# A change to a kernel

A Trainium2 kernel in raw Bass. Each change is traced through the code before it is run; then its result is given, and at the end why.

## The inputs

The reference program's inputs, by name, type and shape:

~~~text
L0_attn_x: float32 [8, 512, 128]
L0_attn_norm_w: float32 [128]
L0_attn_in_proj_w: float32 [772, 128]
L0_attn_conv_w: float32 [256, 1, 4]
L0_attn_conv_b: float32 [256]
L0_attn_A_log: float32 [4]
L0_attn_D: float32 [4]
L0_attn_dt_bias: float32 [4]
L0_attn_out_proj_w: float32 [128, 256]
L0_ffn_Wg: float32 [8, 128]
L0_ffn_W1: float32 [8, 512, 128]
L0_ffn_b1: float32 [8, 512]
L0_ffn_Wo: float32 [128, 256]
L0_ffn_bo: float32 [128]
L1_attn_ln_w: float32 [128]
L1_attn_ln_b: float32 [128]
L1_attn_Wh: float32 [128, 512]
L1_attn_bh: float32 [512]
L1_attn_Wqk: float32 [128, 128]
L1_attn_bqk: float32 [128]
L1_attn_qk_w: float32 [4, 128]
L1_attn_qk_b: float32 [4, 128]
L1_attn_rel_table: float32 [32]
L1_attn_Wout: float32 [256, 128]
L1_attn_bout: float32 [128]
L1_ffn_w_gate: int32 [384, 128]
L1_ffn_w_up: int32 [384, 128]
L1_ffn_w_down: int32 [128, 384]
~~~

## The kernel

This version passes the check below. Parts that the changes do not touch are left out, as marked.

~~~python
import concourse.bass as bass
from concourse import mybir
from contextlib import ExitStack
ALU = mybir.AluOpType
ACT = mybir.ActivationFunctionType
AX = mybir.AxisListType
F32 = mybir.dt.float32
F32R = mybir.dt.float32r
BF16 = mybir.dt.bfloat16
I32 = mybir.dt.int32
U32 = mybir.dt.uint32
P = 128
SEQS, TOK = 8, 512
CH = TOK // P
NT = SEQS * CH
HEADS, HD = 4, 64
INNER = HEADS * HD
EXPERTS, HID = 8, 256
# ... lines 19 to 24 left out
GCAP = tuple(n * TOK for n in GSEQS)
GTILES = tuple(2 * n // P + EXPERTS - 1 for n in GCAP)
GFIRST = (0, GTILES[0])
SLOTS = sum(GTILES)
# ... lines 29 to 37 left out
def build(nc, x_in, vectors, rows, in_wT, W1T, b1, squares, W4, b4, Wff, out):
    ctx = ExitStack()
    with ctx:
# ... lines 41 to 50 left out
        def bank(b):
            return ps[:, b, :]
        ident = sb("ident", [P, P])
# ... lines 54 to 60 left out
        far4 = sb("far4", [P, HEADS, P], BF16)
# ... lines 62 to 71 left out
        w_dt = sb("w_dt", [P, 2, HEADS], F32R)
# ... lines 73 to 98 left out
        z_cols, near, before = w_in[:, 0:TOK], w_in[:, TOK:TOK + P], w_in[:, TOK + P:TOK + 2 * P]
# ... lines 100 to 138 left out
        g_rows = [nc.dram_tensor(f"g_rows{g}", [GTILES[g] * P, HID], F32, kind="Internal").ap() for g in range(2)]
# ... lines 140 to 144 left out
        NC = NT * HEADS
        dt_t, ecum_t, etail_t, dec_t = (sb(n, [P, SEQS, CH, HEADS]) for n in ("dt_t", "ecum_t", "etail_t", "dec_t"))
        expA = sb("expA", [P, HEADS])
        parts = sb("parts", [P, NT, P], BF16)
        headrows = sb("headrows", [P, HEADS, P], BF16)
        headrows_neg = sb("headrows_neg", [P, HEADS, P], BF16)
# ... lines 151 to 171 left out
        dtx = sb("dtx", [P, 2, INNER])
        wdtx = sb("wdtx", [P, INNER])
        spare = Zr[2][:].rearrange("p c d -> p (c d)")
        cparts = [a.bitcast(BF16).rearrange("p (q n) -> p q n", q=3) for a in (wdtx[:, 0:3 * HALF // 2], spare[:, 0:3 * HALF // 2])]
        Edec = sb("Edec", [P, 2, HEADS, P])
# ... lines 177 to 229 left out
        G_made, T_made, D_made, E_made, M_made, dtx_made, btok_made, wdtx_made = (
            sem("A_" + n) for n in ("G", "T", "D", "E", "M", "dtx", "btok", "wdtx"))
        Y_made, y1_made, y_made, S_made, sd_made, st_made, YT_made, yf_made, yg_made, out_made = (
# ... lines 233 to 241 left out
        slotT_made, slot_hi, slot_lo, h_made, tanh_made, g_made = (
# ... lines 243 to 271 left out
        QUADS = [(g, q) for g in range(2) for q in range((GTILES[g] + 3) // 4)]
        def quad_tiles(g, q):
            return range(4 * q, min(4 * q + 4, GTILES[g]))
        def quad_loads(n):
            return 16 * sum(len(quad_tiles(*QUADS[m])) for m in range(n % AHEAD, n + 1, AHEAD))
        def quad_end(n):
            g, q = QUADS[n]
            return GFIRST[g] + quad_tiles(g, q)[-1] + 1
        PAIRS = (max(GTILES) + 1) // 2
# ... lines 281 to 295 left out
            if i < 3:
                engine.wait_ge(resB_tile, (i + 1) * CH)
            else:
                engine.wait_ge(resB_made, i - 2)
        def z_ring(stage, i):
# ... lines 301 to 309 stand in the diff
        FIRST_Z = (2, 5)
        MOE_BANKS = (2, 7)
# ... lines 312 to 318 stand in the diff
                sp.dma_start(X[:].rearrange("p (j two) c d -> p j (two c) d", two=2)[:, j],
                             x_pairs[j].rearrange("(c p) d -> p c d", p=P)).then_inc(x_loaded, 16)
            def w1_pair(j):
                sp.dma_start(w1.rearrange("p (j two) n -> p j two n", two=2)[:, j],
                             w1_pairs[j].rearrange("e p n -> p e n")).then_inc(w1_loaded, 16)
# ... lines 324 to 332 left out
            for dst, src in ((columns[:], vectors), (w_in[:], in_wT), (shared[:], rows.to_broadcast([P, 296])),
# ... lines 334 to 353 left out
            def decay_rows(b):
# ... lines 355 to 359 left out
                sp.dma_start(parts[0:3 * HEADS, b * NT // 2:(b + 1) * NT // 2, :],
                             parts_scratch[half].rearrange("(t r n) -> r t n", r=3 * HEADS, n=P)).then_inc(rows_moved[b], 16)
            decay_rows(0)
            for g in range(2):
                for first in range(0, GROWS[g], CLEAR):
                    sp.dma_start(z_rows[g][first:first + CLEAR, :].rearrange("(p r) d -> p r d", p=P),
                                 zero[:].unsqueeze(1).to_broadcast([P, CLEAR // P, P])).then_inc(cleared[g], 16)
# ... lines 367 to 372 left out
            def load_quad(n):
                g, q = QUADS[n]
# ... lines 375 to 387 left out
            for n, (g, q) in enumerate(QUADS):
                if n + AHEAD < len(QUADS):
                    if QUADS[n + AHEAD] == (1, 0):
# ... lines 391 to 401 left out
        def _(pool):
            pool.memset(ident[:], 0.0).then_inc(set_g, 1)
# ... lines 404 to 409 left out
            pool.affine_select(out=ident[:], in_=ident[:], compare_op=ALU.not_equal, fill=1.0, base=0,
# ... lines 411 to 418 left out
            pool.tensor_copy(identb[:], ident[:]).then_inc(consts, 1)
# ... lines 420 to 425 left out
            def power(stage, i):
                n = stage * SEQS + i
                k = 2 if stage == 2 else 1
                pool.wait_ge(zvar_made, n - SEQS + 1)
                pool.wait_ge(z_made, n * CH)
                pool.tensor_tensor(rstds[:, 0:k], vars_t[:, 0:k], mhalf[:, 0:k], ALU.pow).then_inc(zpow_made, 1)
            def res_power(stage, i):
                pool.wait_ge(rvar_made, RES_AT[stage, i] + 1)
                pool.tensor_tensor(rtemp[:, 0] if stage == 2 else res_rstd[:, i], rvar[:], mhalf[:, 0], ALU.pow)\
                    .then_inc(rpow_made, 1)
            def scatter(i, c):
                if c == 0 and i in (0, SPLIT):
                    pool.wait_ge(cleared[group(i)], 16 * (GROWS[group(i)] // CLEAR))
                pool.wait_ge(dest_made, i + 1)
                pool.wait_ge(z_made, (SEQS + i) * CH + c + 1)
                for k in range(2):
                    pool.indirect_dma_start(z_rows[group(i)], bass.IndirectOffsetOnAxis(ap=dest[:, i, k, c:c + 1], axis=0),
                                            Zr[i % 4][:, c], None).then_inc(scattered[i % 4], 16)
            def gather(t):
                i, c = divmod(t, CH)
                if t in (0, SPLIT * CH):
                    pool.wait_ge(back_made, group(i) + 1)
                    for k in range(4):
                        pool.wait_ge(slot_stored[k], 16 * (PAIRS // 4) * (group(i) + 1))
                if t >= CH:
                    pool.wait_ge(acc_made, t - CH + 1)
                for k in range(2):
                    pool.indirect_dma_start(got[:, c, k], None, g_rows[group(i)],
                                            bass.IndirectOffsetOnAxis(ap=back[:, i, k, c:c + 1], axis=0))\
                        .then_inc(gathered[c], 16)
            def gate(step, place):
                for i, at in gate_at(step):
                    if place == 0 and at == 2:
                        res_power(1, i)
                    if place == 0 and at == 4:
                        power(1, i)
                if place == 1:
                    for i, c in SCATTER_AT.get(step, ()):
                        scatter(i, c)
# ... lines 465 to 480 left out
            for k in sorted(set(BUCKETS[16:])):
                first, many = BUCKETS.index(k), BUCKETS.count(k)
                pool.tensor_scalar(shifted[:, first:first + many], table[:, k:k + 1].to_broadcast([GROUP, many]),
# ... lines 484 to 499 left out
            pool.affine_select(out=headrows[:], in_=headrows[:], compare_op=ALU.is_ge, fill=0.0, base=0,
                               pattern=[[-3, HEADS], [0, P]], channel_multiplier=1).then_inc(set_g, 1)
            power0(6)
            pool.affine_select(out=far4[:], in_=far4[:], compare_op=ALU.is_ge, fill=FAR, base=0,
                               pattern=[[0, HEADS], [1, P]], channel_multiplier=-1).then_inc(set_g, 1)
            power0(7)
            pool.wait_ge(set_g, 12)
            pool.affine_select(out=headrows[:], in_=headrows[:], compare_op=ALU.is_ge, fill=0.0, base=2,
                               pattern=[[3, HEADS], [0, P]], channel_multiplier=-1).then_inc(set_g, 1)
# ... lines 509 to 515 left out
            def late_dt(part):
# ... lines 517 to 526 left out
                if part == 3:
# ... lines 528 to 532 left out
                    step(pool.tensor_tensor(m[:, 7].rearrange("p (t h) -> p t h", h=HEADS),
                                            dt.rearrange("p (t h) -> p t h", h=HEADS),
                                            expA[:].unsqueeze(1).to_broadcast([P, NT // 2, HEADS]), ALU.mult))
                    assert steps_p[0] == 19
            pool.wait_ge(consts, 11)
            pool.affine_select(out=upto[:], in_=upto[:], compare_op=ALU.is_ge, fill=0.0, base=0,
                               pattern=[[1, EXPERTS], [-1, EXPERTS]], channel_multiplier=0).then_inc(consts, 1)
            pool.affine_select(out=earlier[:], in_=onesb[:], compare_op=ALU.is_ge, fill=0.0, base=-1,
                               pattern=[[1, P]], channel_multiplier=-1).then_inc(consts, 1)
            pool.wait_ge(set_g, 14)
            pool.wait_ge(consts, 13)
# ... lines 544 to 556 stand in the diff
                else:
                    pool.wait_ge(conv2_made, i * 3 + k - 1)
                pool.wait_ge(taps_made, i * 3 + k)
                pool.tensor_tensor(u[:, 1, k:], u[:, 1, k:], taps[k - 1][:, 0:TOK - k], ALU.add).then_inc(conv2_made, 1)
# ... lines 561 to 574 stand in the diff
                    gateA(i * CH + c - 1, (c + 3) % CH, par if c > 0 else 1 - par)
                if c == 1 and not last:
                    convA(i + 1, 2)
                    convA(i + 1, 3)
                gate(i * CH + c, 1)
# ... lines 580 to 582 left out
                pool.wait_ge(yf_made, 2 * t + 2)
                pool.wait_ge(gz_made, 2 * (t // CH) + 2)
                pool.tensor_tensor(yf[:, c % 2], yf[:, c % 2], gz[par][:, :, cols(c)], ALU.mult).then_inc(yg_made, 1)
            def stageA(i, par, first=False, last=False):
                for c in range(CH):
# ... lines 588 to 594 stand in the diff
                               pattern=[[1, P]], channel_multiplier=-1).then_inc(fillers, 1)
            stageA(1, 1)
            for n, (lo, w, hi) in enumerate(((w4_lo, w4s, w4_hi), (wff_lo, wff, wff_hi))):
                pool.wait_ge(set_a, n + 3)
                pool.tensor_tensor(lo[:], w[:], hi[:].bitcast(F32), ALU.subtract).then_inc(wlo_made, 1)
# ... lines 600 to 618 stand in the diff
                j = i + 2
                if i + 4 < SEQS:
                    gather((i + 4) * CH)
                    gather((i + 4) * CH + 1)
                power(2 + j // SEQS, j % SEQS)
                if i + 4 < SEQS:
                    gather((i + 4) * CH + 2)
                    gather((i + 4) * CH + 3)
                if i + 3 < SEQS:
                    res_power(2, i + 3)
                if i > 0:
                    res_power(3, i - 1)
                pool.wait_ge(cz_made, (i + 1) * CH)
                pool.tensor_tensor(z1[:], z1[:], bout_rows[:].unsqueeze(1).to_broadcast([P, CH, P]), ALU.add)\
# ... lines 633 to 635 left out
            power(3, 2)
            res_power(3, SEQS - 1)
# ... lines 638 to 640 left out
            def stageD(i, first=0, last=False):
                if not last and first < 2:
                    power(3, i + 2)
                if first < 1:
                    lastD(i - 2)
                if first < 2:
                    res_power(4, i - 1)
            for i in range(SEQS):
                stageD(i, first=max(2 - i, 0), last=i >= SEQS - 2)
            res_power(4, SEQS - 1)
            lastD(SEQS - 2)
        @block.scalar
        def _(act):
# ... lines 654 to 658 left out
            def z(stage, i, tiles=range(CH)):
                n = stage * SEQS + i
                if tiles[0] == 0:
# ... lines 662 to 667 left out
                    elif stage == 2 and i < 2:
# ... lines 669 to 684 left out
            def gate(step, place):
                for i, at in gate_at(step):
                    if place == 0 and at in (5, 6):
                        z(1, i, range(2 * at - 10, 2 * at - 8))
                    if place == 0 and at == 7:
                        act.wait_ge(z_cols_T, i + 1)
                        act.wait_ge(logits_made, i)
                        act.activation(z_cols, bank(7), ACT.Copy).then_inc(z_cols_made, 1)
# ... lines 693 to 698 left out
            for k in range(2):
                act.activation(one_hot[k], ident[0:EXPERTS, 4 * k:4 * k + 4].unsqueeze(2).to_broadcast([EXPERTS, 4, P]), ACT.Copy)\
# ... lines 701 to 712 left out
            def cum_exp(b):
                part = slice(b * SEQS // 2, (b + 1) * SEQS // 2)
                act.wait_ge(cum_copied, 2 * b + 2)
                for dst, src in ((ecum_t, sm[b][:, 3]), (etail_t, sm[b][:, 4]), (dec_t, (cum_all(0), sm[1][:, 2])[b])):
# ... lines 717 to 751 left out
            def bcA(i, n, par):
# ... lines 753 to 756 left out
                elif not isinstance(i, int) or i > 0:
# ... lines 758 to 764 left out
            def decayA(i, c):
                if c < CH - 1:
                    act.wait_ge(T_made, i * CH + c + 1)
                    if i * 3 + c > 1:
                        act.wait_ge(S_made, i * 3 + c - 1)
# ... lines 770 to 773 left out
            def stepA(i, c, par, first=False, last=False):
                if c < CH - 1:
                    decayA(i, c + 1)
                gate(i * CH + c, 0)
                if c == 0:
# ... lines 779 to 782 left out
                    act.wait_ge(S_made, i * 3 + 1)
# ... lines 784 to 828 left out
            def slot_tanh(n):
                act.wait_ge(h_made, n + 1)
                if n >= 4:
                    act.wait_ge(g_made, n - 3)
# ... lines 833 to 842 left out
            def store_pair(g, j, many):
                r = ring(g, j)
                act.wait_ge(g_made, GFIRST[g] + j + many)
# ... lines 846 to 848 left out
            for n, (g, q) in enumerate(QUADS):
                for j in quad_tiles(g, q):
                    if j == 4:
                        weights_exp(g)
                    if g == 0 and 0 < j and j % 2 == 0 and NT + j // 2 - 1 < GATE_END:
                        gate(NT + j // 2 - 1, 0)
                    slot_tanh(GFIRST[g] + j)
                    if j % 2 == 0 and j > 0:
# ... lines 857 to 867 stand in the diff
            def siluC(i, par, n):
                act.wait_ge(cproj_made, i * 5 + PROJ_AT[n] + 1)
                if n == 0:
                    act.wait_ge(var_made, i * 4)
                    act.activation(qkf[:], bank(2), ACT.Silu).then_inc(cact_made, 1)
                elif n in (1, 4):
# ... lines 874 to 964 left out
        def _(dve):
# ... lines 966 to 969 left out
            def stats(stage, i):
                bn_stats(stage, i)
                bn_aggr(stage, i)
# ... lines 973 to 988 left out
            def bn_stats(stage, i):
                n = stage * SEQS + i
                dve.wait_ge(mv_made, n * CH)
                if stage > 0:
                    dve.wait_ge(x_new, n - SEQS + 1)
                for c in range(CH):
                    dve.bn_stats(stats_t[:, c], X[:, i, c]).then_inc(stats_made, 1)
            def bn_aggr(stage, i):
                n = stage * SEQS + i
                dve.wait_ge(stats_made, (n + 1) * CH)
                dve.wait_ge(scale_made, n)
                for c in range(CH):
                    dve.bn_aggr(mv[:, c], stats_t[:, c]).then_inc(mv_made, 1)
                if stage > 0:
                    dve.wait_ge(mv_made, (n + 1) * CH)
                    dve.wait_ge(zpow_made, n - SEQS)
                    ins = dve.tensor_scalar(vars_t[:, 0], mv[:, :, 1], LN_EPS, None, ALU.add)
                    if stage == 2:
                        ins = dve.tensor_scalar(vars_t[:, 1], mv[:, :, 1], 1.0 + LN_EPS, LN_EPS * LN_EPS, ALU.mult, ALU.add)
                    ins.then_inc(zvar_made, 1)
            def x_add(stage, i):
                n = RES_AT[stage, i]
                dve.wait_ge(rpow_made, n + 1)
                if stage == 2:
                    ln_op(dve.tensor_tensor(res_rstd[:, i], rtemp[:, 0], weight[:, i], ALU.mult))
                    dve.wait_ge(ln_step, steps_ln[0])
                for c in range(CH):
                    ins = dve.scalar_tensor_tensor(X[:, i, c], RES[:, i, c], res_rstd[:, i, c:c + 1], X[:, i, c],
                                                   ALU.mult, ALU.add)
                ins.then_inc(x_new, 1)
                constant(stage, i)
# ... lines 1020 to 1032 left out
            def rstats(stage, i):
                rbn_stats(stage, i)
                rbn_aggr(stage, i)
            def rbn_stats(stage, i):
                n = RES_AT[stage, i]
                dve.wait_ge(rmv_made, n * CH)
                if stage == 1:
                    dve.wait_ge(resA_made, (i + 1) * CH)
                elif stage == 2:
                    resB_done(dve, i)
                elif stage == 3:
                    dve.wait_ge(resC_made, i + 1)
                else:
                    dve.wait_ge(resD_made, i + 1)
                for c in range(CH):
                    dve.bn_stats(rstats_t[:, c], RES[:, i, c]).then_inc(rstats_made, 1)
            def rbn_aggr(stage, i):
                n = RES_AT[stage, i]
                dve.wait_ge(rstats_made, (n + 1) * CH)
                dve.wait_ge(rpow_made, n)
                for c in range(CH):
                    dve.bn_aggr(rmv[:, c], rstats_t[:, c]).then_inc(rmv_made, 1)
                dve.wait_ge(rmv_made, (n + 1) * CH)
                ln_op(dve.tensor_copy(means[:, stage - 1, i], rmv[:, :, 0]))
                if stage == 2:
                    ln_op(dve.tensor_tensor(wsquare[:, i], weight[:, i], weight[:, i], ALU.mult))
                    dve.wait_ge(ln_step, steps_ln[0])
                    ln_op(dve.tensor_tensor(wsquare[:, i], wsquare[:, i], rmv[:, :, 1], ALU.mult))
                    dve.wait_ge(ln_step, steps_ln[0])
                    dve.tensor_scalar(rvar[:], wsquare[:, i], LN_EPS, None, ALU.add).then_inc(rvar_made, 1)
                else:
                    dve.tensor_scalar(rvar[:], rmv[:, :, 1], LN_EPS, None, ALU.add).then_inc(rvar_made, 1)
# ... lines 1065 to 1068 left out
            def gate_logits(i, step):
                dve.wait_ge(YT_made, min(step, NT))
                dve.wait_ge(out_made, min(step - 1, NT))
# ... lines 1072 to 1074 left out
            def gate_picks(i):
# ... lines 1076 to 1085 left out
                in_gate(dve.tensor_tensor(pick, iota8[:].unsqueeze(1).unsqueeze(1).to_broadcast([P, 2, CH, EXPERTS]),
                                          topf[:].unsqueeze(3).to_broadcast([P, 2, CH, EXPERTS]), ALU.is_equal))
# ... lines 1088 to 1095 left out
            def below_top(g):
                q = gseqs(g)
                n = GSEQS[g]
                dve.tensor_tensor(below[:, q, :, 0:EXPERTS], lg[:, q], top[:, q, :, 0:1].to_broadcast([P, n, CH, EXPERTS]),
# ... lines 1100 to 1115 left out
            def gate_rows(i, step):
                dve.wait_ge(YT_made, min(step, NT))
                dve.wait_ge(out_made, min(step - 1, NT))
# ... lines 1119 to 1121 left out
                dve.tensor_tensor(rowbase[:], bank(2)[:, 3 * P:3 * P + CH * EXPERTS].rearrange("p (c e) -> p c e", c=CH),
                                  regions[:, group(i)].unsqueeze(1).to_broadcast([P, CH, EXPERTS]), ALU.add)\
                   .then_inc(rk_read, 1)
            def gate_dests(i):
                dve.wait_ge(rk_read, i + 1)
                in_gate(dve.tensor_tensor(rowpick[:], picks[:, i], rowbase[:].unsqueeze(1).to_broadcast([P, 2, CH, EXPERTS]),
# ... lines 1128 to 1131 left out
            def slot_table(g, part):
                T, done = GTILES[g], g * 15
# ... lines 1134 to 1142 left out
                if part == 0:
# ... lines 1144 to 1149 left out
                    dve.tensor_tensor(ends, upto[:], nt.unsqueeze(1).to_broadcast([P, EXPERTS, EXPERTS]), ALU.mult)\
# ... lines 1151 to 1155 left out
                    dve.tensor_tensor(cmp, end[0:1].unsqueeze(1).to_broadcast([1, T, EXPERTS]),
                                      tilef[0:1, 0:T].unsqueeze(2).to_broadcast([1, T, EXPERTS]), ALU.is_le)\
                       .then_inc(table_v, 1)
                    dve.tensor_tensor(delta, end, nt, ALU.subtract).then_inc(table_v, 1)
                elif part == 1:
                    dve.wait_ge(table_v, done + 8)
                    dve.reduce_sum(spare[:, 0, 0:T], cmp, AX.X).then_inc(table_v, 1)
                    dve.tensor_tensor(cmpw, cmp, width[0:1].unsqueeze(1).to_broadcast([1, T, EXPERTS]), ALU.mult)\
# ... lines 1164 to 1172 left out
                else:
                    dve.tensor_tensor(moved, picks[:, seqs].rearrange("p s k c e -> p (s k c) e"),
                                      delta.unsqueeze(1).to_broadcast([P, many, EXPERTS]), ALU.mult).then_inc(table_v, 1)
# ... lines 1176 to 1181 left out
            def gate(step, place):
                for i, at in gate_at(step):
                    if place == 1 and at == 4:
                        scales(1, i)
                    if place == 1 and at == 8:
                        gate_logits(i, step)
                    if place == 2 and at == 8:
                        gate_picks(i)
                    if place == 2 and at == 9:
                        gate_rows(i, step)
                        gate_dests(i)
                    if place == 2 and at in (10, 11, 12) and i + 1 in (SPLIT, SEQS):
                        slot_table(group(i), at - 10)
                    if place == 2 and at == 1:
                        rstats(1, i)
                    if place == 2 and at == 2:
                        x_add(1, i)
                    if place == 2 and at == 3:
                        stats(1, i)
            dve.memset(credit[:, 1:2], 0.0).then_inc(hf_made, DCREDIT)
            def vars0(i):
                bn_aggr(0, i)
# ... lines 1204 to 1218 left out
            cb = lambda a: a.unsqueeze(1).to_broadcast([P, NT // 2, HEADS])
            th3 = lambda a: a.rearrange("p (t h) -> p t h", h=HEADS)
# ... lines 1221 to 1225 left out
            def dt_in(b):
                dve.wait_ge(dt_made, (b + 1) * SEQS // 2)
                raw = bank(2 + b)[:, 0:2 * HALF].rearrange("p (t k h) -> p t k h", k=2, h=HEADS)
                step(dve.tensor_tensor(th3(sm[b][:, 0]), raw[:, :, 0], cb(dtb[:]), ALU.add))
                step(dve.tensor_tensor(th3(sm[b][:, 0]), th3(sm[b][:, 0]), raw[:, :, 1], ALU.add))
            def dt_steps(part):
# ... lines 1232 to 1239 left out
                elif part == 1:
# ... lines 1241 to 1277 left out
            def stage0(i):
                if i + 2 < SEQS:
                    if i % 2 == 0:
                        dve.wait_ge(x_loaded, (i + 4) * 8)
                    bn_stats(0, i + 2)
# ... lines 1283 to 1298 left out
            bn_stats(0, 0)
# ... lines 1300 to 1303 left out
            bn_stats(0, 1)
# ... lines 1305 to 1333 left out
            def heads(a):
                return a.rearrange("p (h d) -> p h d", h=HEADS)
            def byhead(a, i, c):
                return a[:, i, c, :].unsqueeze(2).to_broadcast([P, HEADS, HD])
            def chunk_in(i, c):
                t = i * CH + c
                if c < CH - 1:
                    dve.wait_ge(btok_made, i * 3 + c + 1)
# ... lines 1342 to 1350 stand in the diff
                dve.tensor_tensor(Mdec[:, c % 2], Edec[:, c % 2],
                                  bank(5)[:, cols(c)].unsqueeze(1).to_broadcast([P, HEADS, P]), ALU.mult)\
                   .then_inc(M_made, 1)
            def residA(t, i, c):
                dve.wait_ge(out_made, t + 1)
                dve.wait_ge(YT_made, min(t + 2, NT))
# ... lines 1357 to 1371 left out
            def stepA(i, c, par, first=False, last=False):
# ... lines 1373 to 1376 left out
                if c > 0:
# ... lines 1378 to 1380 left out
                    dve.tensor_tensor(heads(ytok[:, c % 2]), heads(bank(6)[:, INNER:2 * INNER]), byhead(ecum_t, i, c),
                                      ALU.mult).then_inc(y1_made, 1)
                    if c < CH - 1:
                        dve.wait_ge(S_made, i * 3 + c + 1)
# ... lines 1385 to 1395 left out
                if t == NT - 1:
                    slot_rest(0)
                gate(t, 1)
# ... lines 1399 to 1407 left out
                gate(t, 2)
# ... lines 1409 to 1422 left out
            def slot_gate(n):
                dve.wait_ge(tanh_made, n + 1)
                r = ring(0, n) if n < GTILES[0] else ring(1, n - GTILES[0])
                if r > 7:
                    dve.wait_ge(slot_stored[r // 2 % 4], 16 * (r // 8))
                dve.scalar_tensor_tensor(slot_g[:, r % 8], half_tanh[:, n % 4], 1.0, bank(H_BANKS[n % 4])[:, 0:HID],
                                         ALU.add, ALU.mult).then_inc(g_made, 1)
# ... lines 1430 to 1436 left out
            def residB_tile(t):
                i, c = divmod(t, CH)
                dve.wait_ge(moe_made, t + 1)
                ins = dve.scalar_tensor_tensor(RES[:, i, c], bo_rows[:], both[:, i, c:c + 1], bank(MOE_BANKS[t % 2])[:, 0:P],
                                               ALU.mult, ALU.add)
                ins.then_inc(resB_tile, 1)
# ... lines 1443 to 1448 left out
            residA(NT - 2, SEQS - 1, CH - 2)
            yfA(NT - 1, CH - 1, 1, True)
            slot_gate(0)
            residA(NT - 1, SEQS - 1, CH - 1)
            for n, (g, q) in enumerate(QUADS):
                for j in quad_tiles(g, q):
                    if g == 0 and 0 < j and NT + j // 2 - 1 < GATE_END:
# ... lines 1456 to 1463 stand in the diff
                        expert_weights(g)
                    if GFIRST[g] + j > 0:
# ... lines 1466 to 1491 stand in the diff
                    dve.wait_ge(o_made, (i - 1) * 2)
                for k in (2, 0, 3, 1):
                    dve.tensor_scalar(qv[par][:, k], qkf[:], qkw[:, k:k + 1], qkb[:, k:k + 1], ALU.mult, ALU.add)\
                       .then_inc(var_made, 1)
            def residC(i):
# ... lines 1497 to 1504 left out
            def stageC(i, par, last=False):
# ... lines 1506 to 1513 left out
                dve.scalar_tensor_tensor(quad, bank(6).rearrange("p (c i) -> p c i", c=CH), 1.0 / GROUP,
                                         near.unsqueeze(1).to_broadcast([P, CH, P]), ALU.mult, ALU.add)\
                   .then_inc(att_made, 1)
                dve.wait_ge(s2_made, i + 1)
                dve.tensor_tensor(lin, bank(7).rearrange("p (c i) -> p c i", c=CH),
                                  before.unsqueeze(1).to_broadcast([P, CH, P]), ALU.mult).then_inc(att_made, 1)
# ... lines 1520 to 1530 left out
                x_add(2 + j // SEQS, j % SEQS)
# ... lines 1532 to 1537 left out
                if moe:
                    residB(i + 3, 4)
                    rbn_stats(2, i + 3)
# ... lines 1541 to 1543 left out
                for half in range(2):
# ... lines 1545 to 1547 left out
                    dve.tensor_tensor(og[:, half], bank(6 + half), gt[par][:, half], ALU.mult).then_inc(og_made, 1)
                    if half == 0 and moe:
                        rbn_aggr(2, i + 3)
                if i > 0:
                    rstats(3, i - 1)
                if last:
# ... lines 1554 to 1560 stand in the diff
            gatedD(0, EARLY_D, 0)
            x_add(3, 2)
            stats(3, 2)
            residC(SEQS - 1)
            rstats(3, SEQS - 1)
            scales(3, 2)
# ... lines 1567 to 1574 left out
            def stageD(i, par, first=0, last=0):
                for m in range(3):
                    if m == 0 and first < 2 and last < 1:
                        x_add(3, i + 2)
# ... lines 1579 to 1590 left out
                if first < 2:
                    rstats(4, i - 1)
# ... lines 1593 to 1596 left out
            for half in range(2):
                dve.wait_ge(resD_made, SEQS + half)
                for c in (2 * half, 2 * half + 1):
                    dve.bn_stats(rstats_t[:, c], RES[:, i, c]).then_inc(rstats_made, 1)
                if half == 0:
                    lastD(SEQS - 2)
            rbn_aggr(4, i)
# ... lines 1604 to 1617 left out
        def _(pe):
# ... lines 1619 to 1623 left out
            def keep_busy(many, b):
                for k in range(many):
                    pe.matmul(bank(b).rearrange("p (k n) -> p k n", k=4), identb[:],
                              identb[:].unsqueeze(1).to_broadcast([P, 4, P]), start=True, stop=True)
            def zT(stage, i, free=None, value=0):
# ... lines 1629 to 1632 left out
                for c in range(CH):
                    ins = pe.transpose(bank(5)[:, cols(c)], Zr[z_ring(stage, i)][:, c], ident[:])
                ins.then_inc(zT_made, 1)
            def gate(step, place):
                for i, at in gate_at(step):
                    if place == at - 7 and at in (8, 9):
                        if step < NT:
                            pe.wait_ge(yf_made, 2 * (step - 1))
                        else:
                            pe.wait_ge(resA_made, NT)
                    if place == 2 and at == 9:
                        last = i + 1 in (SPLIT, SEQS)
# ... lines 1645 to 1652 stand in the diff
                        pe.matmul(rank.rearrange("p (c e) -> p c e", c=CH), onesb[:],
                                  counts[:, i].unsqueeze(1).to_broadcast([P, CH, EXPERTS]), start=False, stop=False,
                                  skip_group_check=True)
                        for c in range(CH - 1):
                            n = CH - 1 - c
                            ins = pe.matmul(rank[:, (c + 1) * EXPERTS:].rearrange("p (c e) -> p c e", c=n), onesb[:],
                                            pickb[:, c].unsqueeze(1).to_broadcast([P, n, EXPERTS]), start=False,
                                            stop=c == CH - 2 and not last, skip_group_check=True)
                        if last:
                            pe.matmul(total, onesb[:], counts[:, i], start=False, stop=False, skip_group_check=True)
                            for c in range(CH):
                                ins = pe.matmul(total, onesb[:], pickb[:, c], start=False, stop=c == CH - 1,
                                                skip_group_check=True)
                        ins.then_inc(rank_made, 1)
                    if place == 1 and at == 8:
                        pe.wait_ge(z_cols_made, i + 1)
                        pe.wait_ge(rk_read, i)
                        for c in range(CH):
                            ins = pe.matmul(bank(2)[:, 3 * P + c * EXPERTS:3 * P + (c + 1) * EXPERTS], z_cols[:, cols(c)],
                                            wg[:], start=True, stop=True, skip_group_check=True)
                        ins.then_inc(logits_made, 1)
                    if place == 0 and at == 7:
                        pe.wait_ge(z_made, (SEQS + i + 1) * CH)
                        pe.wait_ge(st_made, 3 * min(step // CH + 1, SEQS))
                        pe.wait_ge(z_cols_made, i)
                        for c in range(CH):
                            ins = pe.transpose(bank(7)[:, cols(c)], Zr[i % 4][:, c], ident[:])
                        ins.then_inc(z_cols_T, 1)
            def zt(par, c=None):
# ... lines 1682 to 1688 stand in the diff
                pe.matmul(cum_all(b), allneg, sm[b][:, 7], start=True, stop=True).then_inc(cum_in_psum, 1)
            def parts_T(b):
                pe.wait_ge(parts_made, 6 * b + 5)
                for q in range(3):
                    ins = pe.transpose(partsT_bank(b)[:, q * P:(q + 1) * P], cparts[b][:, q], identb[:])
                ins.then_inc(partsT_in_psum, 1)
            def stage0(i):
                if i > 0:
                    keep_busy(2, 6)
                zT(0, i)
                pe.wait_ge(w1_loaded, (i // 2 + 1) * 16)
                pe.wait_ge(early_loaded, 16 * NEARLY)
# ... lines 1701 to 1706 stand in the diff
                keep_busy(1 if i > 0 else 0, 6)
                pe.wait_ge(lo_made, i + 1)
                pe.wait_ge(wlo_made, 1)
                for c in range(CH):
                    dst = bank(2 + i // 4)[:, 0:2 * HALF].rearrange("p (s c r) -> p s c r", s=SEQS // 2, c=CH)[:, i % 4, c]
                    zh, zl = XT_hi[:, i, cols(c)], XT_lo[:, i, cols(c)]
                    pe.matmul(dst[:, 0:2 * HEADS], zh, w_dt[:].rearrange("p k h -> p (k h)"), start=True, stop=False,
                              skip_group_check=True)
                    ins = pe.matmul(dst[:, 0:HEADS], zl, w_dt[:, 0], start=False, stop=True, skip_group_check=True)
# ... lines 1716 to 1737 left out
            def chunk_in(i, c, par):
# ... lines 1739 to 1748 left out
                pe.wait_ge(dtx_made, t)
                for half in range(2):
                    ins = pe.transpose(bank(3)[:, cols(half)], xc[par][:, half, cols(c)], ident[:])
                if c < CH - 1:
                    ins = pe.transpose(bank(3)[:, INNER:INNER + P], Bf[:, cols(c)], ident[:])
# ... lines 1754 to 1757 left out
                for h in range(HEADS):
                    ins = pe.matmul(bank(4)[:, cols(h)], headrows[:, h, :], parts[:, t, :], start=False,
                                    stop=h == HEADS - 1)
# ... lines 1761 to 1776 left out
            def yT_A(t, c):
                pe.wait_ge(y_made, t + 1)
                pe.wait_ge(yf_made, 2 * t)
                for half in range(2):
                    ins = pe.transpose(bank(2)[:, cols(half)], ytok[:, c % 2, cols(half)], ident[:])
                ins.then_inc(YT_made, 1)
            def slot_T(n):
                g, q = QUADS[n]
                pe.wait_ge(slot_loaded[n % AHEAD], quad_loads(n))
                pe.wait_ge(slot_lo, n)
                if n == 0:
                    pe.wait_ge(E_made, NT)
                tiles = quad_tiles(g, q)
                for j in tiles:
                    ins = pe.transpose(bank(4)[:, cols(j % 4)], slot_z[n % AHEAD][:, j % 4], ident[:])
                ins.then_inc(slotT_made, 1)
            def stepA(i, c, par, first=False, last=False):
# ... lines 1794 to 1796 left out
                gate(t, 0)
                if t == NT - 1:
# ... lines 1799 to 1801 left out
                for h in range(HEADS):
                    ins = pe.matmul(bank(6)[:, h * HD:(h + 1) * HD], Mdec[:, c % 2, h],
                                    dtx[:, c % 2, h * HD:(h + 1) * HD], start=True, stop=True)
# ... lines 1805 to 1808 left out
                if c < CH - 1:
                    pe.wait_ge(wdtx_made, i * 3 + c + 1)
# ... lines 1811 to 1817 left out
                    pe.matmul(bank(7)[:, 0:INNER], Btok[:, (i * 3 + c) % 2], wdtx[:], start=True, stop=True).then_inc(S_made, 1)
# ... lines 1819 to 1827 left out
                gate(t, 1)
                gate(t, 2)
# ... lines 1830 to 1860 left out
            def slot_h(n, quad, j, expert):
                if n == 0:
                    pe.wait_ge(gz_made, 2 * SEQS)
                elif n == 2:
                    pe.wait_ge(dtx_made, NT)
                    pe.wait_ge(btok_made, 3 * SEQS)
                elif n == 3:
                    pe.wait_ge(M_made, NT)
                elif n > 3:
                    pe.wait_ge(g_made, n - 3)
# ... lines 1871 to 1876 left out
            def accT_B(t, b):
# ... lines 1878 to 1880 left out
                for h in range(2):
                    ins = pe.transpose(bank(b)[:, cols(h)], acc[:, t % CH, cols(h)], ident[:])
                ins.then_inc(accT_in_psum, 1)
            def moe_out(t, b):
                pe.wait_ge(accT_made, t + 1)
                if t == 0:
                    pe.wait_ge(resA_made, NT)
# ... lines 1888 to 1896 left out
            for n, (g, q) in enumerate(QUADS):
# ... lines 1898 to 1903 left out
                for j in tiles:
                    if g == 0 and 0 < j and NT + j // 2 - 1 < GATE_END:
                        if j % 2 == 0:
                            gate(NT + j // 2 - 1, 0)
                            gate(NT + j // 2 - 1, 1)
                        elif j > 2:
                            gate(NT + j // 2 - 1, 2)
                    slot_h(GFIRST[g] + j, n, j, experts[j - 4 * q])
                    if g == 0 and j == 0:
                        outA(NT - 2, CH - 2)
                        yT_A(NT - 1, CH - 1)
# ... lines 1915 to 1921 stand in the diff
                    if g == 1 and j - 2 in MOE_AT:
                        accT_B(MOE_AT.index(j - 2), 6)
            def w4p(a, b):
                return w4_hi[:, a:b], w4_lo[:, a:b]
            def projC(i, par, n):
# ... lines 1927 to 1932 left out
                elif n in (1, 4):
# ... lines 1934 to 1968 left out
            def stageC(i, par, last=False):
# ... lines 1970 to 1984 left out
                for c in range(CH):
                    ins = pe.transpose(bank(2)[:, cols(c)], q[:, 3, cols(c)], ident[:])
# ... lines 1987 to 2030 left out
            zT(2, 0, g_made, SLOTS - 2)
# ... lines 2032 to 2071 left out
def kernel(L0_attn_x, L0_attn_norm_w, L0_attn_in_proj_w, L0_attn_conv_w, L0_attn_conv_b, L0_attn_A_log, L0_attn_D,
# ... lines 2073 to 2087 left out
    arrays = dict(
        x=L0_attn_x,
        vectors=np.concatenate([
            columns(L0_attn_norm_w), halves(np.asarray(L0_attn_conv_w).reshape(INNER, 4)), halves(L0_attn_conv_b),
            halves(np.repeat(np.asarray(L0_attn_D), HD)), columns(L1_attn_ln_w), columns(L1_attn_ln_b),
# ... lines 2093 to 2109 left out
~~~

## The check

Each version is built for the chip and then run in the instruction-level simulator with its race detector on. The run must end, and the outputs must be finite and agree with the reference within bounds. A version can fail by a data race, a semaphore race, a deadlock, NaN or inf, wrong values, a read of memory that it has not written, or a refusal by the build. The simulator fills memory that was never written with NaN and refuses most reads of bytes that still belong to an earlier tile. The race detector takes semaphore waits and drains, with what follows from them, as order. Queue order serves between TensorE's matmuls and transposes, except in the row-tile case below; on another engine it does not order a compute instruction's write after an earlier compute instruction's read, whatever the distance. It also counts as data races, when nothing orders them, two engines on one PSUM bank and 32-partition quadrant, reads included; two matmuls from different row tiles of one tiling mode into one bank and quadrant; and two Pool instructions in which different Q7 cores both read or both write the same 16 partitions, the cores being counted from each operand's start partition. A wait on an engine's compute instruction covers its earlier compute instructions. Most reads of SBUF or PSUM bytes last written under another tensor's name are refused, padding included.

## Change 1, to the kernel above

~~~diff
--- before.py
+++ after.py
@@ -301,9 +301,9 @@
             return {0: 0, 1: i % 4, 2: i % 2, 3: 0}[stage]
         SCATTER_AT = {14: ((0, 0),), 15: ((0, 1),), 16: ((0, 2),), 18: ((0, 3), (1, 0)), 19: ((1, 1),), 20: ((1, 2),),
                       22: ((1, 3), (2, 0)), 23: ((2, 1),), 24: ((2, 2),), 26: ((2, 3), (3, 0)), 27: ((3, 1),),
-                      28: ((3, 2), (3, 3)), 30: ((4, 0),), 31: ((4, 1),), 32: ((4, 2), (4, 3)),
-                      34: ((5, 0), (5, 1)), 36: ((5, 2), (5, 3)), 38: ((6, 0), (6, 1)), 39: ((6, 2), (6, 3)),
-                      42: ((7, 0), (7, 1)), 43: ((7, 2), (7, 3))}
+                      28: ((3, 2), (3, 3)), 30: ((4, 0),), 31: ((4, 1),)}
+        SCATTER_TILE = ((4, 2, 0), (4, 3, 2), (5, 0, 5), (5, 1, 9), (5, 2, 11), (5, 3, 13), (6, 0, 15), (6, 1, 17),
+                        (6, 2, 19), (6, 3, 21), (7, 0, 23), (7, 1, 25), (7, 2, 27), (7, 3, 29))
         GATE_END = CH * SEQS + 13
         H_BANKS = (0, 1, 3, 5)
         LATE_CUM, LATE_ROWS = 5, 9
@@ -312,7 +312,7 @@
         OUT_BANKS = [5, 5, 5, 5, 4, 4, 5, 5]
         GATE_BANKS, UP_BANKS = (0, 4, 3), (1, 2, 6)
         EARLY_D = 2
-        MOE_AT = (14, 16, 18, 20, 22, 24, 26, 28, 30, 32, 33, 34)
+        MOE_AT = (8, 10, 12, 14, 16, 18, 20, 22, 24, 26, 28, 30)
         @block.sync
         def _(sp):
             def x_pair(j):
@@ -544,13 +544,6 @@
             for g in range(P // GROUP):
                 pool.memset(before[GROUP * g:GROUP * (g + 1), 0:GROUP * (g + 1)], 0.0).then_inc(fillers, 1)
             pool.wait_ge(fillers, 2 + P // GROUP)
-            def decayedA(i, c):
-                pool.wait_ge(dtx_made, i * CH + c + 1)
-                pool.wait_ge(S_made, i * 3 + c)
-                pool.tensor_tensor(wdtx[:].rearrange("p (h d) -> p h d", h=HEADS),
-                                   dtx[:, c % 2].rearrange("p (h d) -> p h d", h=HEADS),
-                                   etail_t[:, i, c, :].unsqueeze(2).to_broadcast([P, HEADS, HD]), ALU.mult)\
-                    .then_inc(wdtx_made, 1)
             def convA(i, k):
                 if k == 1:
                     pool.wait_ge(tap_made, i * 2 + 2)
@@ -561,14 +554,11 @@
             def stepA(i, c, par, first=False, last=False):
                 gate(i * CH + c, 0)
                 if c + 1 < CH - 1:
-                    decayedA(i, c + 1)
                     pool.wait_ge(st_made, i * 3 + c + 1)
                     pool.tensor_tensor(Sd.rearrange("p (h d) -> p h d", h=HEADS),
                                        St.rearrange("p (h d) -> p h d", h=HEADS),
                                        dec_t[:, i, c + 1, :].unsqueeze(2).to_broadcast([P, HEADS, HD]), ALU.mult)\
                         .then_inc(sd_made, 1)
-                elif c == CH - 1 and not last:
-                    decayedA(i + 1, 0)
                 if c == 1 and not last:
                     convA(i + 1, 1)
                 if not (first and c == 0):
@@ -588,7 +578,6 @@
                     stepA(i, c, par, first, last)
             for k in range(1, 4):
                 convA(0, k)
-            decayedA(0, 0)
             stageA(0, 0, first=True)
             pool.wait_ge(rel_loaded, 16 * (P // GROUP))
             pool.affine_select(out=near, in_=near, compare_op=ALU.is_ge, fill=FAR, base=0,
@@ -600,19 +589,22 @@
             for i in range(2, SEQS):
                 stageA(i, i % 2, last=i == SEQS - 1)
             gateA(NT - 1, CH - 1, 1)
-            for step in range(NT, GATE_END):
-                gate(step, 0)
-                gate(step, 1)
-            for t in range(2 * CH + 3):
+            for i, c, tile in SCATTER_TILE:
+                pool.wait_ge(g_made, tile + 1)
+                scatter(i, c)
+                if (i, c) == (4, 3):
+                    res_power(1, SEQS - 1)
+                if (i, c) == (5, 0):
+                    power(1, SEQS - 1)
+            for t in range(4 * CH):
+                pool.wait_ge(g_made, GTILES[0] + 2 * t + 2)
                 gather(t)
-            res_power(2, 0)
-            gather(3 * CH - 1)
-            gather(3 * CH)
-            power(2, 0)
-            gather(3 * CH + 1)
-            gather(3 * CH + 2)
-            gather(3 * CH + 3)
-            res_power(2, 1)
+                if t == 9:
+                    res_power(2, 0)
+                if t == 12:
+                    power(2, 0)
+                if t == 14:
+                    res_power(2, 1)
             power(2, 1)
             res_power(2, 2)
             def stageC(i):
@@ -857,11 +849,11 @@
                         store_pair(g, j - 2, 2)
                     if j == GTILES[g] - 1:
                         store_pair(g, j - j % 2, 1 + j % 2)
-                    if j % 4 == 1 and n + 1 < len(QUADS):
+                    if j % 4 == 0 and n + 1 < len(QUADS):
                         slot_halves(n + 1)
                     if g == 1 and j - 2 in MOE_AT:
                         accT_copy(MOE_AT.index(j - 2), 6)
-                    if g == 1 and j == 34:
+                    if g == 1 and j == 30:
                         z(2, 0)
             hi(2, 0, ZT_hi[0][:], h_made, quad_end(len(QUADS) - 2))
             set_of(ACT.Silu)
@@ -1342,9 +1334,12 @@
                 else:
                     dve.wait_ge(T_made, t + 1)
                 dve.wait_ge(Y_made, i * CH + max(c - 1, 0))
-                dve.wait_ge(wdtx_made, i * 3 + max(c - 1, 0))
                 dve.tensor_tensor(heads(dtx[:, c % 2]), heads(bank(3)[:, 0:INNER]), byhead(dt_t, i, c), ALU.mult)\
                    .then_inc(dtx_made, 1)
+                if c < CH - 1:
+                    dve.wait_ge(S_made, i * 3 + c)
+                    dve.wait_ge(dtx_made, t + 1)
+                    dve.tensor_tensor(heads(wdtx[:]), heads(dtx[:, c % 2]), byhead(etail_t, i, c), ALU.mult).then_inc(wdtx_made, 1)
             def decayed(i, c):
                 dve.wait_ge(E_made, i * CH + c + 1)
                 dve.wait_ge(G_made, i + 1)
@@ -1456,8 +1451,6 @@
                         if j % 2 == 0:
                             gate(NT + j // 2 - 1, 0)
                             gate(NT + j // 2 - 1, 1)
-                        elif j > 2:
-                            gate(NT + j // 2 - 1, 2)
                     if j == 3:
                         below_top(g)
                     if j == 6:
@@ -1466,26 +1459,25 @@
                         slot_gate(GFIRST[g] + j)
                     if j % 4 == 1 and n + 1 < len(QUADS):
                         slot_rest(n + 1)
+                    if g == 0 and 2 < j and j % 2 == 1 and NT + j // 2 - 1 < GATE_END:
+                        gate(NT + j // 2 - 1, 2)
                     if g == 1 and j in MOE_AT:
                         combine(MOE_AT.index(j))
                     if g == 1 and j - 5 in MOE_AT:
                         residB_tile(MOE_AT.index(j - 5))
-                    if g == 1 and j in (26, 34):
-                        rbn_stats(2, (j - 26) // 8)
-                    if g == 1 and j in (27, 35):
-                        rbn_aggr(2, (j - 27) // 8)
-                    if g == 1 and j in (30, 37):
-                        x_add(2, (j - 30) // 7)
-                    if g == 1 and j == 31:
-                        bn_stats(2, 0)
-                    if g == 1 and j == 32:
-                        bn_aggr(2, 0)
-                    if g == 1 and j == 33:
+                    if g == 1 and j in (20, 28, 36):
+                        rbn_stats(2, (j - 20) // 8)
+                    if g == 1 and j in (21, 29, 37):
+                        rbn_aggr(2, (j - 21) // 8)
+                    if g == 1 and j in (24, 33):
+                        x_add(2, (j - 24) // 9)
+                    if g == 1 and j in (25, 34):
+                        bn_stats(2, (j - 25) // 9)
+                    if g == 1 and j in (26, 35):
+                        bn_aggr(2, (j - 26) // 9)
+                    if g == 1 and j == 29:
                         scales(2, 0)
             lo(2, 0, ZT_lo[0][:], ZT_hi[0][:])
-            bn_stats(2, 1)
-            residB_tile(3 * CH - 1)
-            bn_aggr(2, 1)
             def variants(i, par):
                 dve.wait_ge(cact_made, i * 5 + 1)
                 if not isinstance(i, int) or i > 0:
@@ -1554,7 +1546,6 @@
                     lo(3, 1, ZT_lo[1][:], ZT_hi[1][:])
             variants(0, 0)
             scales(2, 1)
-            rstats(2, 2)
             dve.wait_ge(fillers, 7)
             for i in range(SEQS):
                 stageC(i, i % 2, last=i == SEQS - 1)
@@ -1645,8 +1636,9 @@
                         rank = bank(2)[:, 3 * P:3 * P + CH * EXPERTS]
                         total = bank(2)[:, 3 * P + CH * EXPERTS:3 * P + (CH + 1) * EXPERTS]
                         pe.wait_ge(lg_read, i + 1)
-                        for k in range(5):
-                            pe.matmul(bank(2)[:, 3 * P:4 * P], ident[:], ident[:], start=True, stop=True)
+                        if step < NT:
+                            for k in range(5):
+                                pe.matmul(bank(2)[:, 3 * P:4 * P], ident[:], ident[:], start=True, stop=True)
                         pe.wait_ge(pick_made, i + 1)
                         pe.matmul(rank, earlier[:], pickb[:].rearrange("p c e -> p (c e)"), start=True, stop=False,
                                   skip_group_check=True)
@@ -1682,7 +1674,7 @@
                 part = slice(0, TOK) if c is None else cols(c)
                 return ZT_hi[par][:, part], ZT_lo[par][:, part]
             pe.wait_ge(consts, 5)
-            keep_busy(22, 6)
+            keep_busy(30, 6)
             def dt_cum(b):
                 pe.wait_ge(*((step_v, 17), (step_p, 19))[b])
                 pe.matmul(cum_own(b), cumneg, sm[b][:, 7], start=True, stop=True).then_inc(cum_in_psum, 1)
@@ -1701,6 +1693,8 @@
                 if i > 1:
                     pe.wait_ge(w1lo_made, i - 1)
                 pe.matmul(bank(i % 2), centre, w1[:, i, :], start=True, stop=False)
+                if i == 0:
+                    keep_busy(9, 6)
                 pe.wait_ge(bias_made, 5)
                 pe.matmul(bank(i % 2), one_hot[i // 4][:, i % 4], b1_hi, start=False, stop=False)
                 pe.matmul(bank(i % 2), one_hot[i // 4][:, i % 4], b1_lo, start=False, stop=True).then_inc(fold_made, 1)
@@ -1915,7 +1909,7 @@
                     if g == 0 and j == 1:
                         pe.wait_ge(resA_made, NT - 1)
                         outA(NT - 1, CH - 1)
-                    if j % 4 == 1 and n + 1 < len(QUADS):
+                    if j % 4 == 0 and n + 1 < len(QUADS):
                         slot_T(n + 1)
                     if g == 1 and j - 4 in MOE_AT:
                         moe_out(MOE_AT.index(j - 4), MOE_BANKS[MOE_AT.index(j - 4) % 2])
~~~

### Trace

**Step 1, inventory.**
- SCATTER_AT ends at step 31; SCATTER_TILE lists (4,2) to (7,3) against tiles 0 to 29.
- MOE_AT becomes 8, 10 … 30.
- Pool loses `decayedA`: buffer wdtx, semaphore wdtx_made, waits dtx_made and S_made, and three call sites.
- Pool's tail `for step in range(NT, GATE_END): gate(step, 0); gate(step, 1)` becomes the SCATTER_TILE loop plus explicit `res_power(1, SEQS - 1)` and `power(1, SEQS - 1)`. Gathers 0 to 15 now wait on g_made.
- ACT: `slot_halves` moves to j % 4 == 0, and `z(2, 0)` to j == 30.
- DVE `chunk_in` writes wdtx and drops its wdtx_made wait. `gate(..., 2)` moves behind slot_gate/slot_rest. Stage-2 statistics move to other j.
- PE: the five filler matmuls into bank 2 run only for step < NT; more keep_busy into bank 6; `slot_T` moves to j % 4 == 0.

**Step 2, wdtx on the Vector engine.** The new write needs dtx complete: `dve.wait_ge(dtx_made, t + 1)` stands between. The previous reader of wdtx is the S matmul of the chunk before: `dve.wait_ge(S_made, i * 3 + c)` covers it, for example 0 at (0,0), 2 at (0,2), 3 at (1,0). wdtx_made still gets three increments per sequence, now all from DVE, and PE's `wdtx_made, i * 3 + c + 1` matches. Both SBUF inputs start at partition 0, so the operands are legal.

**Step 3, the dropped wait in chunk_in.** Does the write of dtx[c % 2] follow the read of the same half by the wdtx product two chunks earlier? Queue order does not count here. At (i,3) the earlier read is (i,1). chunk_in(i,2) waited S_made i*3+2, which is S(i,1), and PE issued that after wdtx_made i*3+2. At c = 0 the Y_made wait for i*CH covers the preceding sequence, since PE had issued its S matmuls earlier. Ordered through PE. The exact place of the chunk_in call in DVE's stepA is left out, so whether its S_made wait could cross a PE wait rests on unseen lines; S(i,c) needs M, dtx and wdtx of its own chunk, and the printed lines show no cycle.

**Step 4, wdtx first use.** cparts[0] is a bitcast of wdtx, read by `parts_T` on PE. PE issues its first chunk_in transposes later, and DVE's dtx write waits on those, directly or through btok_made. etail_t was already reached by Pool through DVE's dtx_made, so DVE had that order too.

**Step 5, what the removed Pool loop did.** Pool's `gate(step, 0)` issues `res_power(1, i)` at `at == 2` and `power(1, i)` at `at == 4`. The body of gate_at is left out, so its mapping has to come from the users.
- PE at `at == 7` waits `st_made, 3 * min(step // CH + 1, SEQS)` before this step's S matmul. That can be met only when c = 3, as st of c = 2 is made from S(i,2). So at 7 falls on steps that are 3 mod 4 while step < NT.
- DVE's `residA(NT - 2…)` and `residA(NT - 1…)` come after the last stepA, so residA lags two steps. residA(4i+3) then runs in step 4i+5, and `rstats(1, i)` (at 1, place 2) waits resA_made (i+1)*CH, so at 1 is step 4i+5 or later.
- The old SCATTER_AT put (0,0) at step 14, after dests at at 9. With step = 4(i+1) + at, at 9 is step 13. For i = 7, at 9 is 41, against the old scatter at 42, and at 12 is 44, against GATE_END = 45.

All agree on step = 4(i+1) + at.

**Step 6, which powers fall at step 32 or later.**
- res_power(1,6): 28 + 2 = 30, still inside stepA.
- power(1,5): 24 + 4 = 28, inside stepA.
- power(1,6): 28 + 4 = 32 = NT, the first trip of the removed loop.
- res_power(1,7): 34.
- power(1,7): 36.

Does anything else issue power(1,6)? Pool's stepA calls gate only with i*CH+c up to 31. The code between the last stageA and stageC holds only `gateA`, the SCATTER_TILE loop and the gathers. The new loop has `power(1, SEQS - 1)`, which is i = 7. power(1,6) is issued nowhere.

**Step 7, consequence in counts.** zpow_made for stage 1 gets six increments, from i = 0 to 5. ACT's gate at at 5 and 6 runs `z(1, 6)` in steps 33 and 34, at j = 4 and 6; its waits are left out. The printed lines decide it without them. In `bn_aggr(1, 7)`, n = 15, and `dve.wait_ge(zpow_made, n - SEQS)` asks for 7. Pool's next power is power(1,7), which first does `pool.wait_ge(zvar_made, n - SEQS + 1)`, asking for 8. The eighth zvar_made comes from that same bn_aggr(1,7). The seventh zpow_made would have to come from power(1,7) itself. DVE waits on Pool and Pool on DVE.

**Step 8, can the wait be met otherwise?** zpow_made is incremented by `power`; the next printed calls, power(2, 0) and later, stand behind power(1,7) in Pool's queue. If ACT's z(1,6) waits for its own power, the stop comes earlier: tanh stalls around tile 4, g_made does not reach 6, and Pool stands at (5,0). Either way the run halts.

**Step 9, remaining places.** Gathers: t = 15 asks g_made 39 + 32 = 71 of 78 if GTILES are 39 each (the old MOE_AT value 34 + 5 falling just outside a group of 39 fits this), and acc_made 12 from combine(11) at j = 30. Those can be met. residB_tile(11) now sits at j = 35, before rbn_stats(2, 2) at j = 36. Scatter (5,0) asks g_made 6 and dest 6; the latter comes at step 33, j = 5, after slot_gate(5). These orders hold. The dropped filler matmuls write nothing that is used, since the rank matmul starts with start=True.

**Step 10, weighing.** The wdtx move and the retimed gathers close. The missing power(1,6) leaves zpow_made one short on every schedule, and the cycle between bn_aggr(1,7) and power(1,7) follows without any race first. The remaining doubt is the unseen gate_at, though three separate uses fix its mapping. The forecast is a hang.

Verdict before the run: it deadlocks (chance of passing: 10 in 100).

### Result

The version deadlocked.

~~~text
DeadlockException: Deadlock detected!
simulate(): machine quiescent with 16 timeline(s) still parked — deadlock:
  Core 0: DVE waits for PL, PL waits for DVE.
  Core 0: DVE is stuck at I-4713 (EventSemaphore, just before kernel.py:974): zpow (Sem212) is 6 and must be >= 7. PL I-1132 (TensorTensor, kernel.py:431) would add 1, but comes 12 instructions after I-1112, where PL is stuck; 16 more instructions would add to it.
  Core 0: PL is stuck at I-1112 (EventSemaphore, just before kernel.py:442): S_g (Sem221) is 2 and must be >= 3. DVE I-4718 (TensorScalarPtr, kernel.py:1423) would add 1, but comes 3 instructions after I-4713, where DVE is stuck; 75 more instructions would add to it.
  Core 0: ACT is stuck at I-2251 (Activation, kernel.py:834): G_below (Sem192) is 0 and must be >= 2. DVE I-4719 (TensorTensor, kernel.py:1091) would add 1, but comes 4 instructions after I-4713, where DVE is stuck; 3 m
~~~

## Trying a fix

Step 6 found it: power(1,6) is issued nowhere. DVE needs zpow 7 and has 6, likely in the left-out scales(1,6) at j = 2, earlier than step 7's stop; slot_gate(2) stands behind, so Pool's (4,3) lacks the third S_g. The call must precede that wait.

~~~diff
--- before.py
+++ after.py
@@ -590,4 +590,5 @@
                 stageA(i, i % 2, last=i == SEQS - 1)
             gateA(NT - 1, CH - 1, 1)
+            power(1, SEQS - 2)
             for i, c, tile in SCATTER_TILE:
                 pool.wait_ge(g_made, tile + 1)
~~~

power(1,6) needs zvar_made 7, made by stats(1,6) in step 31, and z_made 56, from z(1,5) in steps 29 and 30. Both stand before slot_gate(0), so Pool reaches the scatters and zpow_made counts 7, then 8 after (5,0). The later gather and stage-2 waits also close by count. What remains is a race the halt hid, for instance an order that decayedA's removed waits gave Pool; that is the smaller chance. Chance of passing: 82 in 100.

The patched version passed the check.

The pass confirms that the missing increment was the fault and that no race of the kind the try left open shows in the simulator; the patched version was not run on a chip. Naming `scales(1,6)` as the stop guessed at left-out lines, which the pass does not settle. The patch cures the fault and keeps the whole change; scatter (4,2) now queues behind one more power. No hunk was tested alone.

## Why change 1 failed

A wait cannot be met when its increment is queued on the other engine behind a wait that itself needs this engine's later work. The rule comes from the code. Before the change, Pool's loop issued `power(1,6)` on its first trip, with no wait on `g_made` before it. With that call gone, the next increment of `zpow_made` is that of `power(1,7)`, behind Pool's wait for a third `g_made`, which DVE would give only after its wait for the seventh `zpow_made`. The Trainium skill's page on debugging hangs lists unsatisfiable semaphore waits as a cause, so a chip would hang too (not run).

The trace in hindsight. The forecast was right, with the right cause: step 6 decided it, finding `power(1,6)` "issued nowhere". Steps 7 and 10 put the stop at "the cycle between bn_aggr(1,7) and power(1,7)"; DVE in fact halts earlier, before `slot_gate(2)`. Step 8's conditional "Pool stands at (5,0)" is likewise not what happened: Pool stood at (4,3), with `g_made` at 2. Step 6's "holds only `gateA`, the SCATTER_TILE loop and the gathers" omits `res_power(2, 0)` to `res_power(2, 2)`, `power(2, 0)` and `power(2, 1)`, which do not supply the seventh increment in time. Step 5 inferred the left-out `gate_at`; the count of 6 supports it. The patched version's pass settles the doubt of step 3 as far as the simulator goes.

To carry over. When a loop of staged calls is replaced by hand-placed ones, list every call it issued on each trip, the first included, and count the increments against the waits on the other engines.
